# A change to a kernel

A Trainium2 kernel in raw Bass for eight cores. Each change is traced through the code before it is run; then its result is given, and at the end why.

## The inputs

From the reference program:

~~~python
kernel_name = 'mk_adj_preln_d2_adj_r2_b9fc50'
~~~

The reference program's inputs, by name, type and shape, before any split over the cores:

~~~text
x: float32 [8, 1024, 128]
adj: float32 [8, 1024, 1024]
L0_gnn_fc_w: float32 [128, 1024]
L0_gnn_fc_b: float32 [1024]
L0_gnn_q_w: float32 [128, 1]
L0_gnn_q_b: float32 [1]
L0_gnn_k_w: float32 [128, 1]
L0_gnn_k_b: float32 [1]
L0_gnn_fp_w: float32 [1024, 128]
L0_gnn_fp_b: float32 [128]
L1_gnn_w_se: float32 [3, 128]
L1_gnn_b_se: float32 [3]
L1_gnn_conv1_w: float32 [128, 128, 1]
L1_gnn_bn1_g: float32 [128]
L1_gnn_bn1_b: float32 [128]
L1_gnn_bn1_m: float32 [128]
L1_gnn_bn1_v: float32 [128]
L1_gnn_conv2_w: float32 [128, 128, 17]
L1_gnn_bn2_g: float32 [128]
L1_gnn_bn2_b: float32 [128]
L1_gnn_bn2_m: float32 [128]
L1_gnn_bn2_v: float32 [128]
L1_gnn_w_msg: float32 [128, 128]
L1_gnn_b_msg: float32 [128]
L1_gnn_w_ih: float32 [384, 256]
L1_gnn_b_ih: float32 [384]
L1_gnn_w_hh: float32 [384, 128]
L1_gnn_b_hh: float32 [384]
~~~

## The kernel

This version passes the check below. Parts that the changes do not touch are left out, as marked.

~~~python
import math
from contextlib import ExitStack
import numpy as np
import concourse.bass as bass
from concourse import mybir
F32 = mybir.dt.float32
F32R = mybir.dt.float32r
ALU = mybir.AluOpType
ACT = mybir.ActivationFunctionType
AX = mybir.AxisListType
CORES = 8
P = 128
N, D, H, S = 1024, 128, 8, 3
T = N // P
HALF = N // 2
QUARTER = N // 4
# ... lines 17 to 22 stand in the diff
HALF_SPAN = (1.0 - SLOPE) / 2
WARM_UP = (18, 4)
RING = 16
R_ROWS = 2
PARTS = ((0, 5), (5, T))
FIRST_PARTS = ((0, T // 2), (T // 2, T))
JOBS = [(0, *part) for part in FIRST_PARTS] + [(h, 0, T) for h in range(1, H - 2)] + [(h, *part) for part in PARTS for h in (H - 2, H - 1)]
JOB_OF_HEAD = [[job[0] for job in JOBS].index(h) for h in range(H)]
JOBS_DONE = (len(JOBS) - 2, len(JOBS))
ROWS_PROD, ROWS_SQ_N, ROWS_SQ_M = (0, 4), (32, 2), (64, 2)
FEATURES = 96
SIDE_ROWS = 4 * S + 4
# ... lines 35 to 40 stand in the diff
for _name, _cols in (("kq_w", 2), ("ident", P), ("fcb", H), ("qk_b", 2), ("bn", 8), ("b_gate", 6), ("b_dist", 2),
                     ("dist_scale", 2), ("minus_lo", 2), ("fp_b", D), ("b_msg", D)):
    VEC[_name] = (_at, _at + _cols)
# ... lines 44 to 51 left out
RAW_COLS = TAPS * D + 6 * D
def build(nc, x, adj_t_in, fc_t_in, fp_in, vecs_in, late_in, raw_in, out, r_dram):
    with ExitStack() as ctx:
        def sb(name, shape, dt=F32):
            return ctx.enter_context(nc.sbuf_tensor(name, shape, dt))
        def sem(name):
            return ctx.enter_context(nc.semaphore(name))
        with nc.sbuf_tensor("ring", [P, RING, N], F32) as ring, nc.sbuf_tensor("adj_t", [P, T, N], F32) as adj_t, \
# ... lines 60 to 72 stand in the diff
        h1_hi, h1_lo = sb("h1_hi", [P, T * W], F32R), sb("h1_lo", [P, T * W], F32R)
        with nc.sbuf_tensor("values2", [P, T, W], F32) as values2, nc.sbuf_tensor("values3", [P, T, W], F32) as values3:
            pass
        dist_l, dist_r = sb("dist_l", [P, T * W], F32R)[:, 0:N], sb("dist_r", [P, T * W], F32R)[:, 0:N]
        values += [values2, values3]
        with nc.sbuf_tensor("r_row0", [P, N], F32) as r_row0:
            pass
        feat = sb("feat", [P, 4 * SIDE, T], F32R)
        r_row = [r_row0, sb("r_row1", [P, N])]
        w_msg_dist, b_msg_dist = sb("w_msg_dist", [P, MSG_COLS]), sb("b_msg_dist", [P, MSG_COLS])
# ... lines 83 to 104 left out
        ones = sb("ones", [P, P])
        minus_half = sb("minus_half", [P, T])
        bn_aff = sb("bn_aff", [P, 2, 2])
        bn_tmp = sb("bn_tmp", [P, 2, 2])
        b_gate = sb("b_gate", [P, 3])
        with nc.sbuf_tensor("fc_t", [P, H, D], F32) as fc_t, nc.sbuf_tensor("fp", [P, H, D], F32) as fp:
            pass
        conv2_hi = sb("conv2_hi", [P, TAPS, D], F32R)
        conv2_lo = sb("conv2_lo", [P, TAPS, D], F32R)
        w_hh_hi = sb("w_hh_hi", [P, 3 * D], F32R)
# ... lines 115 to 125 stand in the diff
        h1 = layer1[:, 1, :].rearrange("p (t d) -> p t d", t=T)
        h1_t = layer1[:, 2, :]
        raw = layer1[:, :, :].rearrange("p k n -> p (k n)")[:, 0:RAW_COLS]
        taps_raw, ih_raw = raw[:, 0:TAPS * D], raw[:, TAPS * D:RAW_COLS]
# ... lines 130 to 142 stand in the diff
        ln = []
        for i in range(2):
# ... lines 145 to 158 left out
        banks = ctx.enter_context(nc.psum_tensor("banks", [P, 8, HALF], F32))
        def bank_pair(i):
            return banks[:, i:i + 2, :].rearrange("p c n -> p (c n)")
        o_ps = [banks[:, 0:3, :], banks[:, 3:6, :]]
        slot_b = bank_pair(6)
        q0_ps = bank_pair(1)
        w_kq_ps, bias_ps = banks[:, 5, :].rearrange("p (h c) -> p h c", h=H), banks[:, 4, 0:H]
        w_first_ps = banks[:, 0, 0:2 * D]
        kt_ps, km_ps = banks[0:H, 0, 2 * P:3 * P], banks[:, 0, 3 * P:3 * P + H]
        kqv_ps = banks[:, 3:6, 0:3 * (KQ + D)].rearrange("p b (k c) -> p b k c", k=3)
# ... lines 169 to 180 stand in the diff
                         (slice(HALF + QUARTER, N), banks[:, 1, 0:QUARTER])]
        def first_values(t):
# ... lines 183 to 198 left out
        split_hi_ready, split_ready, pads_ready = sem("split_hi_ready"), sem("split_ready"), sem("pads_ready")
# ... lines 200 to 211 left out
        z_ready, values_ready = sem("z_ready"), sem("values_ready")
        h0_hi_ready, h0_split = sem("h0_hi_ready"), sem("h0_split")
        w_val_hi_ready, w_val_split = sem("w_val_hi_ready"), sem("w_val_split")
        tile_filled, tile_used = sem("tile_filled"), sem("tile_used")
        rden_ready, head_added, y_ready = sem("rden_ready"), sem("head_added"), sem("y_ready")
        x_half_ready, y_tanh_ready, x1_ready = sem("x_half_ready"), sem("y_tanh_ready"), sem("x1_ready")
        h1_turned, h1_t_ready = sem("h1_turned"), sem("h1_t_ready")
        h1_biased_ready = sem("h1_biased_ready")
        x1_turned, x1_t_ready = sem("x1_turned"), sem("x1_t_ready")
# ... lines 221 to 224 left out
        feat_turned, dist_ready = sem("feat_turned"), sem("dist_ready")
        conv1_product, conv_raw_ready = sem("conv1_product"), sem("conv_raw_ready")
        conv_filled, conv_hi_ready, conv_lo_ready = sem("conv_filled"), sem("conv_hi_ready"), sem("conv_lo_ready")
        msg_product, msg_added, msg_ready = sem("msg_product"), sem("msg_added"), sem("msg_ready")
        dist_product, kern_ready, masked_ready = sem("dist_product"), sem("kern_ready"), sem("masked_ready")
# ... lines 230 to 235 stand in the diff
        w_hh_hi_ready, w_hh_split = sem("w_hh_hi_ready"), sem("w_hh_split")
        gate_h_product, gate_r_product = sem("gate_h_product"), sem("gate_r_product")
# ... lines 238 to 243 left out
        def block(buf, t):
            return buf[:, t * P:(t + 1) * P]
        def half(buf, i):
            return buf[:, i * HALF:(i + 1) * HALF]
        def tile_slot(j, t):
            return (T * j + t) % RING
        def token_columns(part):
            return slice(PARTS[part][0] * P, PARTS[part][1] * P)
        def pieces(part):
            a, b = PARTS[part][0] * P, PARTS[part][1] * P
# ... lines 254 to 261 stand in the diff
            return T * 2 * (h // 2) + T * (t // (T // 2)) + 2 * (t % (T // 2)) + h % 2 + 1
        blk = ctx.enter_context(nc.Block())
        def load_x(eng, part):
            span = slice(*LN_PARTS[0][part])
            eng.dma_start(x_in[:, span, :], x[:, span, :]).then_inc(x_loaded[part], 16)
        @blk.sync
        def _(sp):
# ... lines 269 to 284 left out
            for i, (cols, _) in enumerate(gate_z_pieces):
                sp.wait_ge(out_ready, i + 1)
                sp.dma_start(out[:, cols], out_t[:, cols]).then_inc(out_stored[i], 16)
# ... lines 288 to 290 left out
        def _(pool):
            pool.memset(ones[:, :], 1.0).then_inc(consts_ready, 1)
            pool.memset(minus_half[:, :], -0.5).then_inc(consts_ready, 1)
            def rstd(layer, part):
                s, span = ln[layer], slice(*LN_PARTS[layer][part])
                pool.wait_ge(s["s_mv"], part + 1)
                pool.tensor_scalar(s["var"][:, span], s["mv"][:, span, 1], EPS, None, ALU.add).then_inc(s["s_var"], 1)
# ... lines 298 to 304 left out
            pool.tensor_scalar(wq_rep[:, :], ones[:, :], w_kq[:, H:H + 1], None, ALU.mult).then_inc(wq_rep_ready, 1)
            pool.wait_ge(vecs_loaded[0], 16)
# ... lines 307 to 315 stand in the diff
            pool.tensor_scalar(feat[:, :, :], ones[:, 0:T][:, None, :].to_broadcast([P, 4 * SIDE, T]), 0.0, None, ALU.mult)\
                .then_inc(feat_clear, 1)
            pool.wait_ge(feat_clear, 1)
# ... lines 319 to 324 stand in the diff
            pool.wait_ge(h1_hi_ready, 1)
            pool.tensor_tensor(h1_lo[:, 0:N], h1_t[:, :], h1_hi[:, 0:N].bitcast(F32), ALU.subtract).then_inc(h1_split, 1)
        @blk.tensor
        def _(pe):
            pe.wait_ge(consts_ready, 1)
            for i in range(sum(WARM_UP)):
                if i == WARM_UP[0]:
                    pe.wait_ge(ln[0]["s_mv"], 2)
                pe.matmul(block(slot_b, 0), ones[:, :], ones[:, :], start=True, stop=True)
# ... lines 334 to 347 left out
            def other_value_weights():
                pe.wait_ge(values_ready, 2 * T)
# ... lines 350 to 361 left out
            def pair_values(k):
# ... lines 363 to 365 left out
                cols = slice(k // 2 * 2 * D, (k // 2 + 1) * 2 * D)
# ... lines 367 to 373 left out
            def spread_q0(i):
                cols = slice(i * N // 4, (i + 1) * N // 4)
# ... lines 376 to 415 left out
            def turn_h1(part):
                pe.wait_ge(ln[1]["s_out"], part + 1)
                if part == 0:
                    pe.wait_ge(values_ready, T * H)
                a, b = PARTS[part]
                for t in range(a, b):
                    last = pe.transpose(block(h1_turn_ps[part], t - a), h1[:, t, :], ident)
                last.then_inc(h1_turned, 1)
            def attend(j, side):
                h, first, end = JOBS[j]
                if j >= 2:
                    pe.wait_ge(head_added, j - 1)
                for t in range(T):
# ... lines 429 to 436 left out
                    last.then_inc(tile_used, 1)
# ... lines 438 to 453 left out
            def messages(part):
                pe.wait_ge(h1_t_ready, part + 1)
                for a, b, g in MSG_GROUPS[part]:
                    for t in range(a, b):
                        last = pe.matmul(msg_banks[g][:, t - a, :], block(h1_t, t), w_msg_dist[:, :], start=True, stop=True)
                    last.then_inc(msg_product, 1)
            def first_conv(part):
                if part == 1:
                    pe.wait_ge(conv_hi_ready, 1)
                project(conv1_ps, conv1_w, part, P, conv1_product)
            def turn_features(part):
                pe.wait_ge(feat_clear, 2)
                pe.wait_ge(feat_ready, part + 1)
                a, b = PARTS[part]
                for t in range(a, b):
# ... lines 469 to 491 stand in the diff
            def distances(m):
                if m == 0:
                    pe.wait_ge(dist_ready, 4)
                elif m == 1:
                    pe.wait_ge(conv_hi_ready, 2)
                else:
                    pe.wait_ge(kern_ready, m - 1)
                for i in range(2):
                    rows = slice(i * SIDE, i * SIDE + SIDE_ROWS)
                    last = pe.matmul(half(dist_ps[m % 2], i), block(dist_l, m)[rows, :], half(dist_r, i)[rows, :],
                                     start=True, stop=True)
                last.then_inc(dist_product, 1)
# ... lines 504 to 515 stand in the diff
            def from_in(g, i):
                hi, lo = ((x_conv_hi, x_conv_lo), (nmp_hi, nmp_lo))[i]
                w_hi, w_lo = w_ih_hi[:, i, g * D:(g + 1) * D], w_ih_lo[:, i, g * D:(g + 1) * D]
                return [(w_hi, hi), (w_hi, lo), (w_lo, hi)]
            def gate(slots, early, late_terms, done, by_halves=False):
                for first, group in ((True, early), (False, late_terms)):
                    if not first and group:
                        pe.wait_ge(nmp_ready, 2)
                    for i in range(2):
                        for n, (w, v) in enumerate(group):
                            ends = n == len(group) - 1 and (not first or not late_terms)
                            last = pe.matmul(slots[i], w, half(v, i), start=(first and n == 0), stop=ends,
                                             skip_group_check=True)
# ... lines 529 to 533 left out
            def halves(slot):
                return [half(slot, 0), half(slot, 1)]
            pe.wait_ge(late_loaded, 16)
            pe.wait_ge(w_msg_dist_ready, 1)
            pe.wait_ge(h1_t_ready, 1)
            pe.wait_ge(head_added, JOBS_DONE[0])
            first_conv(0)
            messages(0)
            pe.wait_ge(conv_filled, 1)
# ... lines 543 to 557 stand in the diff
            gate(halves(gate_h_ps), hidden(2), [], gate_h_product)
# ... lines 559 to 564 stand in the diff
                terms = hidden(1) + from_in(1, 0) + from_in(1, 1)
                for n, (w, v) in enumerate(terms):
                    last = pe.matmul(slot, w, v[:, cols], start=(n == 0), stop=(n == len(terms) - 1))
                last.then_inc(gate_z_product, 1)
        @blk.scalar
        def _(act):
            def copy(dst, src):
                return act.activation(dst, src, ACT.Copy)
            load_x(act, 1)
            for part, (a, b) in enumerate(LN_PARTS[0]):
                act.wait_ge(ln_shift_ready, part + 1)
                for t in range((a + b) // 2, b):
                    last = act.activation(h0[:, t, :], x_in[:, t, :], ACT.Identity, bias=ln_shift[:, t:t + 1],
                                          scale=ln[0]["rstd"][:, t:t + 1])
                last.then_inc(h0_act_ready, 1)
            act.wait_ge(kq_product, 1)
            copy(w_kq.rearrange("p (i h) -> p h i", i=2), w_kq_ps[:, :, 0:2]).then_inc(w_kq_ready, 1)
            act.wait_ge(h0_turned, 1)
            act.activation(half(h0_t, 0), half(slot_b, 0), ACT.Relu).then_inc(h0_t_ready[0], 1)
            act.wait_ge(w_product, 1)
            copy(w_val[:, 0:2, :].rearrange("p h d -> p (h d)"), w_first_ps).then_inc(w_val_ready, 1)
            act.wait_ge(q0_ready, 1)
            act.activation(half(r_row[0], 0), half(r_row[0], 0), ACT.Exp, scale=-HALF_SPAN).then_inc(r0_half_ready, 1)
            act.wait_ge(k_low_ready, 1)
            act.activation(p_col[:, :, :], k_low[:, :, :], ACT.Exp, scale=HALF_SPAN).then_inc(p_half_ready, 1)
            act.wait_ge(p_half_ready, 1)
            act.activation(p_col[:, :, :], p_col[:, :, :], ACT.Square, scale=HALF_C)
            act.activation(v_col[:, :, :], k_low[:, :, :], ACT.Exp, scale=SLOPE).then_inc(pv_ready, 1)
            act.wait_ge(pv_ready, 1)
            def scale_values(h):
                for t in range(T):
# ... lines 596 to 599 left out
                    act.activation(values[h][:, t, 0:D], first_values(t) if h == 0 else block(slot_b, t), ACT.Copy,
                                   scale=v_col[:, t, h:h + 1]).then_inc(values_ready, 1)
# ... lines 602 to 612 left out
            def query_rows():
# ... lines 614 to 616 left out
                act.activation(r_col[:, :, :], r_col[:, :, :], ACT.Square, scale=HALF_C).then_inc(r_col_ready, 1)
            def store_query_rows():
                act.wait_ge(r_turned, 1)
                copy(r_turned_sb[:, :], rt_ps).then_inc(r_turned_read, 1)
# ... lines 621 to 624 left out
            act.activation(half(r_row[0], 1), half(r_row[0], 1), ACT.Exp, scale=-HALF_SPAN).then_inc(r0_half_ready, 1)
# ... lines 626 to 628 left out
            copy(h0_hi, h0_t[:, :]).then_inc(h0_hi_ready, 1)
            for k in range(-1, H - 2):
                if k >= 0:
                    scale_pair(k)
                else:
                    act.wait_ge(ln[0]["s_out"], 2)
                    act.wait_ge(h0_act_ready, 2)
                    act.activation(y[:, :, :], h0[:, :, :], ACT.Relu).then_inc(y_ready, 1)
                    act.wait_ge(w_product, 2)
                    copy(w_val_hi, w_rest_ps).then_inc(w_val_hi_ready, 1)
                if k == 2:
                    act.wait_ge(bout_product, 1)
                    copy(b_msg_dist[:, D:MSG_COLS], b_coord_ps).then_inc(b_msg_dist_ready, 1)
                    copy(b_out[:, :], bout_ps).then_inc(b_out_ready, 1)
                    act.wait_ge(raw_loaded, 16)
                    copy(conv2_hi[:, :, :].rearrange("p k o -> p (k o)"), taps_raw).then_inc(split_hi_ready, 1)
                elif k == 3:
                    copy(w_ih_hi[:, :, :].rearrange("p i n -> p (i n)"), ih_raw).then_inc(split_hi_ready, 1)
                    act.wait_ge(late_loaded, 16)
                    copy(w_hh_hi[:, :], w_hh).then_inc(w_hh_hi_ready, 1)
            def tanh_y(part):
                act.wait_ge(head_added, JOBS_DONE[part])
                span = slice(*PARTS[part])
                act.activation(y_tanh[:, span, :], y[:, span, :], ACT.Tanh, scale=0.5).then_inc(y_tanh_ready, 1)
# ... lines 653 to 685 stand in the diff
                act.wait_ge(masked_ready, m + 1)
                copy(kern_hi[m], kern[m]).then_inc(kern_hi_ready, 1)
# ... lines 688 to 707 stand in the diff
                act.wait_ge(gate_r_product, i + 1)
                act.activation(half(r_gate, i), half(gate_r_ps, i), ACT.Tanh, bias=b_gate[:, 0:1], scale=0.5)\
                   .then_inc(r_ready, 1)
            for i in range(2):
                act.wait_ge(n_added, i + 1)
                act.activation(half(r_gate, i), half(r_gate, i), ACT.Tanh, bias=b_gate_in[:, 0, 2:3])\
                   .then_inc(n_ready, 1)
            for i, (cols, slot) in enumerate(gate_z_pieces):
                act.wait_ge(gate_z_product, i + 1)
                act.activation(z_gate[:, cols], slot, ACT.Tanh, bias=b_gate[:, 1:2], scale=0.5).then_inc(z_tanh_ready, 1)
        @blk.vector
        def _(dve):
# ... lines 720 to 803 left out
            def score_tiles(j):
                h, first, end = JOBS[j]
                cols = slice(first * P, end * P)
# ... lines 807 to 812 left out
                for t in range(T):
                    if j == 0 and t % 2 == 0:
                        dve.wait_ge(adj_loaded[t // 2], 16)
                    if T * j + t >= RING:
                        dve.wait_ge(tile_used, T * j + t + 1 - RING)
                    dve.scalar_tensor_tensor(out=ring[:, tile_slot(j, t), cols], in0=r_row[h % R_ROWS][:, cols],
                                             scalar=p_col[:, t, h:h + 1], in1=adj_t[:, t, cols], op0=ALU.max,
                                             op1=ALU.mult).then_inc(tile_filled, 1)
# ... lines 821 to 824 left out
            def add_head(j):
                h, first, end = JOBS[j]
                blocks = end - first
                dve.wait_ge(tile_used, T * (j + 1))
# ... lines 829 to 840 left out
                for i in range(blocks):
                    last = dve.scalar_tensor_tensor(out=y[:, first + i, :], in0=o_block(j, i)[:, 0:D],
                                                    scalar=rden[:, i:i + 1], in1=y[:, first + i, :], op0=ALU.mult,
# ... lines 844 to 857 stand in the diff
                dve.tensor_copy(b_gate[:, 2:3], b_gate_in[:, 1, 2:3]).then_inc(bn_step, 1)
                dve.wait_ge(bn_step, 5)
                dve.tensor_scalar(b_gate[:, :], b_gate[:, :], 0.5, None, ALU.mult).then_inc(bias_ready, 1)
                dve.tensor_scalar(b_dist_diag[:, :], ident[0:S, 0:S], b_dist[0:S, 1:2], None, ALU.mult).then_inc(b_diag_ready, 1)
                dve.wait_ge(vecs_loaded[1], 16)
                dve.tensor_copy(b_msg_dist[:, 0:D], vec("b_msg")).then_inc(b_msg_dist_ready, 1)
            def split_lo(n, lo, whole, hi):
                dve.wait_ge(split_hi_ready, n + 1)
                dve.tensor_tensor(lo, whole, hi.bitcast(F32), ALU.subtract).then_inc(split_ready, 1)
            def first_output(part):
                span = slice(*PARTS[part])
                dve.wait_ge(y_tanh_ready, part + 1)
                dve.scalar_tensor_tensor(out=x1[:, span, :], in0=y_tanh[:, span, :], scalar=0.5,
                                         in1=x_in[:, span, :], op0=ALU.mult, op1=ALU.add).then_inc(x1_ready, 1)
# ... lines 872 to 882 stand in the diff
                    dve.wait_ge(msg_product, g + 1)
                    dve.tensor_tensor(msg_dist[:, a:b, :], msg_banks[g][:, 0:b - a, :],
                                      b_msg_dist[:, None, :].to_broadcast([P, b - a, MSG_COLS]), ALU.add).then_inc(msg_added, 1)
            def features(part):
# ... lines 887 to 889 left out
                twice = s[:, None, :, :].to_broadcast([P, 2, S, n])
                dve.wait_ge(msg_added, 2 + part)
                dve.tensor_tensor(squares[:, :, a:b], s, s, ALU.mult).then_inc(squares_ready, 1)
# ... lines 893 to 911 left out
                dve.tensor_tensor(q_lo, sums, q_hi.bitcast(F32), ALU.subtract).then_inc(feat_lo_ready, 1)
                dve.wait_ge(feat_lo_ready, part + 1)
                dve.tensor_copy(feat_copies[:, :, 1, :, a:b], feat_copies[:, :, 0, :, a:b]).then_inc(feat_ready, 1)
            def rectify_messages():
                dve.wait_ge(msg_added, 3)
                dve.tensor_scalar(msg, msg, 0.0, None, ALU.max).then_inc(msg_ready, 1)
            def mask_kernel(m):
                dve.wait_ge(kern_ready, m + 1)
                dve.tensor_tensor(kern[m], kern[m], adj_t[:, m, :], ALU.mult).then_inc(masked_ready, 1)
            def split_messages():
                dve.wait_ge(msg_hi_ready, 1)
                dve.wait_ge(x1_ready, 2)
                dve.tensor_tensor(msg_lo[:, :, :], msg, msg_hi[:, :, :].bitcast(F32), ALU.subtract).then_inc(msg_split, 1)
            def split_kernel_lo(m):
# ... lines 926 to 935 stand in the diff
                                         in1=half(x_conv_hi, i).bitcast(F32), op0=ALU.max,
                                         op1=ALU.subtract).then_inc(x_conv_ready, 1)
# ... lines 938 to 943 left out
            dve.tensor_tensor(h0_lo, h0_t[:, :], h0_hi.bitcast(F32), ALU.subtract).then_inc(h0_split, 1)
            add_head(0)
            dve.wait_ge(w_val_hi_ready, 1)
            dve.tensor_tensor(w_val_lo, w_rest_ps, w_val_hi.bitcast(F32), ALU.subtract).then_inc(w_val_split, 1)
            for j in range(len(JOBS)):
# ... lines 949 to 960 left out
                elif j == JOB_OF_HEAD[2]:
                    dve.tensor_scalar(x_in[:, :, :], x_in[:, :, :], 0.5, None, ALU.add).then_inc(x_half_ready, 1)
                elif j == JOB_OF_HEAD[3]:
                    split_lo(0, conv2_lo[:, :, :].rearrange("p k o -> p (k o)"), taps_raw,
                             conv2_hi[:, :, :].rearrange("p k o -> p (k o)"))
                elif j == JOB_OF_HEAD[4]:
                    add_output_bias()
# ... lines 968 to 1003 stand in the diff
            dve.wait_ge(gh_ready, 1)
            for i in range(2):
                dve.wait_ge(r_ready, i + 1)
                dve.scalar_tensor_tensor(out=half(gh_half, i), in0=half(r_gate, i), scalar=1.0, in1=half(gh_half, i),
                                         op0=ALU.add, op1=ALU.mult).then_inc(rgh_ready, 1)
            for i in range(2):
                dve.wait_ge(gate_n_product, i + 1)
                dve.wait_ge(rgh_ready, i + 1)
                dve.tensor_tensor(half(r_gate, i), gate_n_ps[i], half(gh_half, i), ALU.add).then_inc(n_added, 1)
            for i in range(2):
                dve.wait_ge(n_ready, i + 1)
                dve.tensor_tensor(half(step, i), half(h1_t, i), half(r_gate, i), ALU.subtract).then_inc(step_ready, 1)
            dve.wait_ge(kept_ready, 1)
            for i, (cols, _) in enumerate(gate_z_pieces):
                dve.wait_ge(z_tanh_ready, i + 1)
                dve.wait_ge(step_ready, 1 if i == 0 else 2)
                dve.scalar_tensor_tensor(out=out_t[:, cols], in0=z_gate[:, cols], scalar=1.0, in1=step[:, cols],
                                         op0=ALU.subtract, op1=ALU.mult).then_inc(step_scaled, 1)
                dve.wait_ge(step_scaled, i + 1)
                dve.scalar_tensor_tensor(out=out_t[:, cols], in0=out_t[:, cols], scalar=0.5, in1=kept[:, cols],
                                         op0=ALU.mult, op1=ALU.add).then_inc(out_ready, 1)
def _side_by_side(columns, widths):
    joined = np.zeros((P, sum(widths)), np.float32)
    at = 0
# ... lines 1028 to 1031 left out
def kernel(**inputs):
# ... lines 1033 to 1044 left out
    for side, groups in enumerate(((ROWS_PROD, ROWS_SQ_M), (ROWS_PROD, ROWS_SQ_N))):
# ... lines 1046 to 1054 left out
    for side, groups in enumerate((((S, 3 * S), (64 + S, 64 + 2 * S)), ((2 * S, 4 * S), (32 + S, 32 + 2 * S)))):
# ... lines 1056 to 1072 left out
    taps = l1("conv2_w").transpose(1, 2, 0).reshape(P, TAPS * D)
# ... lines 1074 to 1090 left out
~~~

## The check

Each version is built for the chip and then run in the instruction-level simulator with its race detector on. The run must end, and the outputs must be finite and agree with the reference within bounds. A version can fail by a data race, a semaphore race, a deadlock, NaN or inf, wrong values, a read of memory that it has not written, or a refusal by the build. The simulator fills memory that was never written with NaN and refuses most reads of bytes that still belong to an earlier tile. The race detector takes semaphore waits and drains, with what follows from them, as order. Queue order serves between TensorE's matmuls and transposes, except in the row-tile case below; on another engine it does not order a compute instruction's write after an earlier compute instruction's read, whatever the distance. It also counts as data races, when nothing orders them, two engines on one PSUM bank and 32-partition quadrant, reads included; two matmuls from different row tiles of one tiling mode into one bank and quadrant; and two Pool instructions in which different Q7 cores both read or both write the same 16 partitions, the cores being counted from each operand's start partition. A wait on an engine's compute instruction covers its earlier compute instructions. Most reads of SBUF or PSUM bytes last written under another tensor's name are refused, padding included.

## Change 1, to the kernel above

~~~diff
--- before.py
+++ after.py
@@ -17,6 +17,10 @@
 W = D + 1
 TAPS = 17
 PAD = TAPS // 2
+EVEN_TAPS, ODD_TAPS = TAPS // 2 + 1, TAPS // 2
+PLANE = (N + 2 * PAD) // 2
+EDGE = PAD // 2
+WIDE = N // 4 + 2
 EPS = 1e-5
 SLOPE = 0.01
 HALF_C = math.exp(30.0)
@@ -35,6 +39,8 @@
 Q_HI, Q_LO = 4 * S + 2, 4 * S + 3
 SIDE = 32
 MSG_COLS = D + S
+FULL_TILES = (5, 6, 7)
+SPLIT_TILES = T - len(FULL_TILES)
 MSG_GROUPS = (((0, 3, 0), (3, 5, 1)), ((5, 8, 2),))
 VEC = {}
 _at = 0
@@ -60,13 +66,17 @@
                 nc.sbuf_tensor("x_in", [P, T, D], F32) as x_in, nc.sbuf_tensor("h0", [P, T, D], F32) as h0:
             pass
         kern_lo_tiles = sb("kern_lo_tiles", [P, T, N], F32R)
-        sb("ring_rest", [P, RING - T, N])
+        tap_sum_lo = sb("tap_sum_lo", [P, ODD_TAPS, D], F32R)
+        sb("ring_rest", [P, RING - T - 2, N])
+        tap_sum_hi = sb("tap_sum_hi", [P, ODD_TAPS, D], F32R)
         kern_hi_tiles = sb("kern_hi_tiles", [P, T, N], F32R)
         msg_lo = sb("msg_lo", [P, T, D], F32R)
         msg_hi = sb("msg_hi", [P, T, D], F32R)
         h0_t = sb("h0_t", [P, N])
         x_conv_hi = sb("x_conv_hi", [P, N], F32R)
-        y = sb("y", [P, T, D])
+        with nc.sbuf_tensor("y", [P, T, D], F32) as y:
+            pass
+        pair_hi, pair_lo = sb("pair_hi", [P, PLANE], F32R), sb("pair_lo", [P, PLANE], F32R)
         with nc.sbuf_tensor("values0", [P, T, W], F32) as values0, nc.sbuf_tensor("values1", [P, T, W], F32) as values1:
             pass
         values = [values0, values1]
@@ -115,11 +125,12 @@
         w_hh_lo = sb("w_hh_lo", [P, 3 * D], F32R)
         w_ih_hi = sb("w_ih_hi", [P, 2, 3 * D], F32R)
         w_ih_lo = sb("w_ih_lo", [P, 2, 3 * D], F32R)
-        conv_hi = sb("conv_hi", [P, N + 2 * PAD], F32R)
-        conv_lo = sb("conv_lo", [P, N + 2 * PAD], F32R)
+        conv_hi = sb("conv_hi", [P, 2, PLANE], F32R)
+        conv_lo = sb("conv_lo", [P, 2, PLANE], F32R)
+        bn_minus = sb("bn_minus", [P, 1])
         nmp_hi, nmp_lo = dist_l, dist_r
         x_conv_lo = sb("x_conv_lo", [P, N], F32R)
-        h0_hi, h0_lo = conv_hi[:, PAD:PAD + N], conv_lo[:, PAD:PAD + N]
+        h0_hi, h0_lo = (buf.rearrange("p e i -> p (e i)")[:, 0:N] for buf in (conv_hi, conv_lo))
         w_val_hi, w_val_lo = x_conv_hi[:, 0:(H - 2) * D], x_conv_lo[:, 0:(H - 2) * D]
         layer1 = sb("layer1", [P, 3, N])
         x1 = layer1[:, 0, :].rearrange("p (t d) -> p t d", t=T)
@@ -130,13 +141,18 @@
         kern = [ring[:, m, :] for m in range(T)]
         msg_dist = ring[:, 12:14, :].rearrange("p k n -> p (k n)")[:, 0:T * MSG_COLS].rearrange("p (t c) -> p t c", t=T)
         msg, coords = msg_dist[:, :, 0:D], msg_dist[:, :, D:MSG_COLS].rearrange("p t c -> p c t")
-        squares, sq = ring[:, 8, 0:S * T].rearrange("p (c t) -> p c t", c=S), ring[:, 8, S * T:(S + 1) * T]
+        sums_at = ring[:, 13, N - (S + 1) * T:N]
+        squares, sq = sums_at[:, 0:S * T].rearrange("p (c t) -> p c t", c=S), sums_at[:, S * T:(S + 1) * T]
+        tap_sum = h0_t.rearrange("p (k o) -> p k o", o=D)
+        taps = taps_raw.rearrange("p (k o) -> p k o", o=D)
         feat_l, feat_r = feat[:, 0:SIDE_ROWS, :], feat[:, 2 * SIDE:2 * SIDE + SIDE_ROWS, :]
         feat_copies = feat.rearrange("p (s k r) t -> p s k r t", s=2, k=2)[:, :, :, 0:SIDE_ROWS, :]
         kern_hi = [kern_hi_tiles[:, m, :] for m in range(T)]
         kern_lo = [kern_lo_tiles[:, m, :] for m in range(T)]
-        conv_raw, h1_biased, x1_t = ring[:, 9, :], ring[:, 10, :], ring[:, 11, :]
-        x_conv = ring[:, 14, :]
+        conv_raw = ring[:, 9, :].rearrange("p (e i) -> p e i", e=2)
+        h1_biased, x1_t = ring[:, 10, :].rearrange("p (f e i) -> p f e i", f=2, e=2), ring[:, 11, :]
+        x_conv, pair_raw = ring[:, 14, :], ring[:, 14, HALF:N]
+        conv_part = [ring[:, 13, 0:HALF].rearrange("p (e i) -> p e i", e=2), ring[:, 12, 0:HALF].rearrange("p (e i) -> p e i", e=2)]
         r_gate, gh_half, z_gate = ring[:, 12, :], ring[:, 13, :], ring[:, 15, :]
         step, kept = ring[:, 0, :], ring[:, 1, :]
         out_t = ring[:, 2, :]
@@ -169,12 +185,13 @@
         rt_ps = banks[0:H * T, 5, 3 * P:4 * P]
         w_rest_ps, bout_ps = slot_b[:, 0:(H - 2) * D], slot_b[:, (H - 2) * D:(H - 1) * D]
         b_coord_ps = slot_b[:, (H - 1) * D:(H - 1) * D + S]
-        h1_turn_ps = [banks[:, 6:8, :].rearrange("p c n -> p (c n)")[:, 0:5 * P], banks[:, 0, 0:3 * P]]
-        conv1_ps, turned_ps = bank_pair(4), [bank_pair(1), banks[:, 6, :]]
-        msg_banks = [banks[:, b, 0:3 * MSG_COLS].rearrange("p (k c) -> p k c", k=3) for b in (6, 7, 0)]
-        conv2_ps = [banks[:, 3, :], banks[:, 0, :]]
+        h1_turn_ps = [banks[:, 6:8, :].rearrange("p c n -> p (c n)")[:, 0:5 * P], banks[:, 2, 0:3 * P]]
+        conv1_ps, turned_ps = bank_pair(4), [bank_pair(6), banks[:, 1, :]]
+        msg_banks = [banks[:, b, 0:3 * MSG_COLS].rearrange("p (k c) -> p k c", k=3) for b in (6, 7, 2)]
+        sums_ps = [banks[:, b, :].rearrange("p (e i) -> p e i", e=2) for b in (3, 6)]
+        odd_ps = [banks[:, b, 0:WIDE] for b in (0, 7)]
         dist_ps = [bank_pair(1), bank_pair(4)]
-        x1_turn_ps, nmp_ps = bank_pair(6), bank_pair(6)
+        x1_turn_ps, nmp_ps = bank_pair(6), [banks[:, 3, :], banks[:, 0, :]]
         gate_h_ps, gate_r_ps = bank_pair(1), bank_pair(4)
         gate_n_ps = [banks[:, 0, :], banks[:, 3, :]]
         gate_z_pieces = [(slice(0, HALF), banks[:, 6, :]), (slice(HALF, HALF + QUARTER), banks[:, 7, 0:QUARTER]),
@@ -230,6 +247,9 @@
         msg_hi_ready, msg_split = sem("msg_hi_ready"), sem("msg_split")
         kern_hi_ready, kern_split = sem("kern_hi_ready"), sem("kern_split")
         nmp_product, nmp_hi_ready, nmp_ready = sem("nmp_product"), sem("nmp_hi_ready"), sem("nmp_ready")
+        tap_sum_ready, tap_sum_hi_ready, tap_sum_split = sem("tap_sum_ready"), sem("tap_sum_hi_ready"), sem("tap_sum_split")
+        pair_ready, pair_hi_ready, pair_split = sem("pair_ready"), sem("pair_hi_ready"), sem("pair_split")
+        conv_mixed = sem("conv_mixed")
         conv2_product, conv2_added = sem("conv2_product"), sem("conv2_added")
         x_conv_hi_ready, x_conv_ready = sem("x_conv_hi_ready"), sem("x_conv_ready")
         h1_hi_ready, h1_split = sem("h1_hi_ready"), sem("h1_split")
@@ -254,8 +274,7 @@
             cuts = [a] + [c for c in (HALF,) if a < c < b] + [b]
             return [slice(c, d) for c, d in zip(cuts, cuts[1:])]
         LN_PARTS = (((0, 4), (4, T)), PARTS)
-        LATE_TAPS = 8
-        DIST_TAPS = (0, 2, 5, 7, 10, 12, 15)
+        DIST_STEPS = (12, 15, 30, 41, 53, 72)
         def values_done(h, t):
             if h < 2:
                 return T * h + t + 1
@@ -307,9 +326,17 @@
             pool.tensor_scalar(bn_tmp[:, :, 0], bn[:, :, 3], EPS, None, ALU.add).then_inc(bn_step, 1)
             pool.wait_ge(bn_step, 1)
             pool.tensor_tensor(bn_tmp[:, :, 1], bn_tmp[:, :, 0], minus_half[:, 0:2], ALU.pow).then_inc(bn_step, 1)
+            def clear(part):
+                return pool.tensor_scalar(part, ones[:, 0:2 * EDGE].rearrange("p (e i) -> p e i", e=2) if len(part.shape) == 3
+                                          else ones[:, 0:EDGE], 0.0, None, ALU.mult)
             pool.wait_ge(late_loaded, 16)
             pool.tensor_copy(w_msg_dist[:, 0:D], w_msg)
             pool.tensor_copy(w_msg_dist[:, D:MSG_COLS], w_dist[:, 0:S]).then_inc(w_msg_dist_ready, 1)
+            pool.wait_ge(values_ready, T * H)
+            for buf in (conv_hi, conv_lo):
+                clear(buf[:, :, 0:EDGE])
+                last = clear(buf[:, :, PLANE - EDGE:PLANE])
+            last.then_inc(pads_ready, 1)
             rstd(1, 0)
             pool.wait_ge(tile_filled, T * JOBS_DONE[0])
             pool.wait_ge(tile_filled, T * len(JOBS))
@@ -319,6 +346,11 @@
             pool.tensor_scalar(feat_l[:, Q_HI - 2:Q_HI, :], ones[:, 0:T][:, None, :].to_broadcast([P, 2, T]), -0.5, None, ALU.mult)
             pool.tensor_scalar(feat_r[:, Q_HI:Q_LO + 1, :], ones[:, 0:T][:, None, :].to_broadcast([P, 2, T]), -0.5, None, ALU.mult)\
                 .then_inc(feat_clear, 1)
+            pool.wait_ge(y_tanh_ready, 2)
+            for buf in (pair_hi, pair_lo):
+                clear(buf[:, 0:EDGE])
+                last = clear(buf[:, PLANE - EDGE:PLANE])
+            last.then_inc(pads_ready, 1)
             rstd(1, 1)
             pool.wait_ge(h1_t_ready, 2)
             pool.tensor_copy(h1_hi[:, 0:N], h1_t[:, :]).then_inc(h1_hi_ready, 1)
@@ -469,23 +501,44 @@
                     last = pe.transpose(block(turned_ps[part], t - a), feat.bitcast(F32)[:, :, t], ident)
                 last.then_inc(feat_turned, 1)
             def convolve(i, side):
-                for k in range(TAPS):
-                    for work in side.get(k, ()):
+                at, odd_at = i * QUARTER, (-1, QUARTER - 2)[i]
+                even, mixed, odd = sums_ps[i][:, 0, :], sums_ps[i][:, 1, :], odd_ps[i]
+                def product(n, ps, w, v, first=False):
+                    for work in side.get(n, ()):
                         work()
-                    at = slice(i * HALF + k, i * HALF + k + HALF)
-                    for n, (w, v) in enumerate(((conv2_hi, conv_hi), (conv2_lo, conv_hi), (conv2_hi, conv_lo))):
-                        if n == 2 and i == 0 and k < LATE_TAPS:
-                            continue
-                        last = pe.matmul(conv2_ps[i], w[:, k, :], v[:, at], start=(k == 0 and n == 0),
-                                         stop=(k == TAPS - 1 and n == 2))
-                    if i == 0 and k == LATE_TAPS - 1:
-                        pe.wait_ge(conv_lo_ready, 1)
-                        for k_late in range(LATE_TAPS):
-                            pe.matmul(conv2_ps[i], conv2_hi[:, k_late, :], conv_lo[:, k_late:k_late + HALF],
-                                      start=False, stop=False, skip_group_check=True)
+                    return pe.matmul(ps, w, v, start=first, stop=False, skip_group_check=True)
+                n = 0
+                for j in range(EVEN_TAPS):
+                    for w in (conv2_hi, conv2_lo):
+                        product(n, even, w[:, 2 * j, :], conv_hi[:, 0, at + j:at + j + QUARTER], n == 0)
+                        n += 1
+                for j in range(1, ODD_TAPS + 1):
+                    for w in (conv2_hi, conv2_lo):
+                        product(n, odd, w[:, 2 * j - 1, :], conv_hi[:, 1, odd_at + j:odd_at + j + WIDE], n == 2 * EVEN_TAPS)
+                        n += 1
+                pe.wait_ge(conv_lo_ready, i + 1)
+                for j in range(EVEN_TAPS):
+                    product(n, even, conv2_hi[:, 2 * j, :], conv_lo[:, 0, at + j:at + j + QUARTER])
+                    n += 1
+                for j in range(1, ODD_TAPS + 1):
+                    product(n, odd, conv2_hi[:, 2 * j - 1, :], conv_lo[:, 1, odd_at + j:odd_at + j + WIDE])
+                    n += 1
+                pe.wait_ge(pads_ready, 2)
+                pe.wait_ge(tap_sum_split, 1)
+                pe.wait_ge(pair_hi_ready, i + 1)
+                for j in range(EVEN_TAPS):
+                    for hi in (True, False):
+                        w = (conv2_hi if hi else conv2_lo)[:, 0, :] if j == 0 else (tap_sum_hi if hi else tap_sum_lo)[:, j - 1, :]
+                        product(n, mixed, w, pair_hi[:, at + j:at + j + QUARTER])
+                        n += 1
+                pe.wait_ge(pair_split, i + 1)
+                for j in range(EVEN_TAPS):
+                    w = conv2_hi[:, 0, :] if j == 0 else tap_sum_hi[:, j - 1, :]
+                    last = product(n, mixed, w, pair_lo[:, at + j:at + j + QUARTER])
+                    n += 1
                 last.then_inc(conv2_product, 1)
             def turn_x1():
-                pe.wait_ge(dist_ready, 4)
+                pe.wait_ge(conv2_added, 2)
                 for t in range(T):
                     last = pe.transpose(block(x1_turn_ps, t), x1[:, t, :], ident)
                 last.then_inc(x1_turned, 1)
@@ -504,12 +557,16 @@
             def pass_messages(m):
                 if m == 0:
                     pe.wait_ge(msg_split, 1)
-                    pe.wait_ge(x1_t_ready, 1)
-                pe.wait_ge(kern_split, m + 1)
-                terms = ((msg_hi, kern_hi), (msg_lo, kern_hi), (msg_hi, kern_lo))
+                    pe.wait_ge(conv2_added, 1)
+                if m in FULL_TILES:
+                    pe.wait_ge(masked_ready, m + 1)
+                    terms = ((msg, kern),)
+                else:
+                    pe.wait_ge(kern_split, m + 1)
+                    terms = ((msg_hi, kern_hi), (msg_lo, kern_hi), (msg_hi, kern_lo))
                 for i in range(2):
                     for n, (sent, tiles) in enumerate(terms):
-                        last = pe.matmul(half(nmp_ps, i), sent[:, m, :], half(tiles[m], i), start=(m == 0 and n == 0),
+                        last = pe.matmul(nmp_ps[i], sent[:, m, :], half(tiles[m], i), start=(m == 0 and n == 0),
                                          stop=(m == T - 1 and n == len(terms) - 1), skip_group_check=True)
                 if m == T - 1:
                     last.then_inc(nmp_product, 1)
@@ -543,15 +600,17 @@
             pe.wait_ge(split_ready, 2)
             pe.wait_ge(pads_ready, 1)
             pe.wait_ge(head_added, JOBS_DONE[1])
-            convolve(0, {8: [lambda: turn_h1(1)], 10: [lambda: messages(1)], 11: [lambda: turn_features(0), lambda: first_conv(1)],
-                         14: [lambda: turn_features(1)]})
-            turn_x1()
-            pe.wait_ge(conv_lo_ready, 2)
-            convolve(1, {k: [lambda m=m: distances(m)] for m, k in enumerate(DIST_TAPS)})
+            convolve(0, {46: [lambda: turn_h1(1)], 58: [lambda: messages(1)],
+                         68: [lambda: turn_features(0), lambda: first_conv(1)]})
+            turn_features(1)
+            pe.wait_ge(conv_filled, 2)
+            convolve(1, {n: [lambda m=m: distances(m)] for m, n in enumerate(DIST_STEPS)})
             for m in range(T):
                 pass_messages(m)
-                if m == 0:
-                    distances(T - 1)
+                if m < T - len(DIST_STEPS):
+                    distances(m + len(DIST_STEPS))
+                if m == 4:
+                    turn_x1()
             pe.wait_ge(kern_ready, T)
             pe.wait_ge(w_hh_split, 1)
             pe.wait_ge(h1_split, 1)
@@ -559,6 +618,7 @@
             pe.wait_ge(x_conv_ready, 2)
             gate(halves(gate_r_ps), hidden(0) + from_in(0, 0), from_in(0, 1), gate_r_product, by_halves=True)
             gate(gate_n_ps, from_in(2, 0), from_in(2, 1), gate_n_product, by_halves=True)
+            pe.wait_ge(x1_t_ready, 1)
             for i, (cols, slot) in enumerate(gate_z_pieces):
                 if i == 2:
                     pe.wait_ge(gh_ready, 1)
@@ -653,33 +713,45 @@
             def copy_h1_t(part):
                 act.wait_ge(h1_turned, part + 1)
                 act.activation(h1_t[:, token_columns(part)], h1_turn_ps[part], ACT.Relu).then_inc(h1_t_ready, 1)
+            def conv_input(part, buf, at):
+                cols = token_columns(part)
+                return act.activation(buf[:, :, at + cols.start // 2:at + cols.stop // 2],
+                                      conv1_ps[:, cols].rearrange("p (i e) -> p e i", e=2), ACT.Relu,
+                                      bias=bn_aff[:, 0, 1:2], scale=bn_aff[:, 0, 0:1])
             def conv_input_hi(part):
-                cols = token_columns(part)
                 act.wait_ge(conv1_product, part + 1)
-                act.activation(conv_hi[:, PAD + cols.start:PAD + cols.stop], conv1_ps[:, cols], ACT.Relu,
-                               bias=bn_aff[:, 0, 1:2], scale=bn_aff[:, 0, 0:1]).then_inc(conv_filled, 1)
+                act.wait_ge(pads_ready, 1)
+                conv_input(part, conv_hi, EDGE).then_inc(conv_filled, 1)
             def conv_input_raw(part):
-                cols = token_columns(part)
-                act.activation(conv_raw[:, cols], conv1_ps[:, cols], ACT.Relu, bias=bn_aff[:, 0, 1:2],
-                               scale=bn_aff[:, 0, 0:1]).then_inc(conv_hi_ready, 1)
+                conv_input(part, conv_raw, 0).then_inc(conv_hi_ready, 1)
+            def split_pairs_hi(part):
+                a, b = token_columns(part).start // 2, token_columns(part).stop // 2
+                act.wait_ge(pair_ready, part + 1)
+                copy(pair_hi[:, EDGE + a:EDGE + b], pair_raw[:, a:b]).then_inc(pair_hi_ready, 1)
             def copy_features(part):
                 cols = token_columns(part)
                 act.wait_ge(feat_turned, part + 1)
                 for side, buf in enumerate((dist_l, dist_r)):
                     copy(buf[0:2 * SIDE, cols], turned_ps[part][side * 2 * SIDE:(side + 1) * 2 * SIDE, 0:cols.stop - cols.start]).then_inc(dist_ready, 1)
             tanh_y(0)
+            act.wait_ge(tap_sum_ready, 1)
+            act.wait_ge(tile_used, T * (len(JOBS) - 1))
+            copy(tap_sum_hi[:, :, :], tap_sum).then_inc(tap_sum_hi_ready, 1)
             copy_h1_t(0)
             act.wait_ge(bias_ready, 2)
             conv_input_hi(0)
             tanh_y(1)
             conv_input_raw(0)
+            split_pairs_hi(0)
             copy_h1_t(1)
+            act.wait_ge(h1_t_ready, 2)
+            act.activation(h1_biased[:, :, :, :], h1_t.rearrange("p (f i e) -> p f e i", f=2, e=2), ACT.Identity,
+                           bias=bn_aff[:, 1, 1:2]).then_inc(h1_biased_ready, 1)
             copy_features(0)
             conv_input_hi(1)
             conv_input_raw(1)
             copy_features(1)
-            act.wait_ge(h1_t_ready, 2)
-            act.activation(h1_biased[:, :], h1_t[:, :], ACT.Identity, bias=bn_aff[:, 1, 1:2]).then_inc(h1_biased_ready, 1)
+            split_pairs_hi(1)
             act.wait_ge(msg_ready, 1)
             copy(msg_hi[:, :, :], msg).then_inc(msg_hi_ready, 1)
             def split_kernel_hi(m):
@@ -688,20 +760,19 @@
             def conv_hi_part(i):
                 act.wait_ge(conv2_added, i + 1)
                 act.activation(half(x_conv_hi, i), half(x_conv, i), ACT.Relu).then_inc(x_conv_hi_ready, 1)
-            act.wait_ge(x1_turned, 1)
-            copy(x1_t[:, :], x1_turn_ps).then_inc(x1_t_ready, 1)
             for m in range(T):
                 act.wait_ge(dist_product, m + 1)
                 act.activation(kern[m], dist_ps[m % 2], ACT.Exp, scale=2.0).then_inc(kern_ready, 1)
-                if m > 0:
+                if 0 < m <= SPLIT_TILES:
                     split_kernel_hi(m - 1)
                 if m == 1:
                     conv_hi_part(0)
-            split_kernel_hi(T - 1)
             conv_hi_part(1)
+            act.wait_ge(x1_turned, 1)
+            copy(x1_t[:, :], x1_turn_ps).then_inc(x1_t_ready, 1)
             act.wait_ge(nmp_product, 1)
             for i in range(2):
-                copy(half(nmp_hi, i), half(nmp_ps, i)).then_inc(nmp_hi_ready, 1)
+                copy(half(nmp_hi, i), nmp_ps[i]).then_inc(nmp_hi_ready, 1)
             act.wait_ge(gate_h_product, 1)
             act.activation(gh_half[:, :], gate_h_ps, ACT.Identity, bias=b_gate[:, 2:3], scale=0.5).then_inc(gh_ready, 1)
             for i in range(2):
@@ -844,14 +915,11 @@
                                                     op1=ALU.add)
                 last.then_inc(head_added, 1)
             def late_biases():
-                for buf in (conv_hi, conv_lo):
-                    for at in (0, PAD + N):
-                        last = dve.tensor_scalar(buf[:, at:at + PAD], ones[:, 0:PAD], 0.0, None, ALU.mult)
-                last.then_inc(pads_ready, 1)
                 dve.wait_ge(bn_step, 2)
                 dve.tensor_tensor(bn_aff[:, :, 0], bn[:, :, 0], bn_tmp[:, :, 1], ALU.mult).then_inc(bn_step, 1)
                 dve.wait_ge(bn_step, 3)
                 dve.tensor_tensor(bn_tmp[:, :, 0], bn[:, :, 2], bn_aff[:, :, 0], ALU.mult).then_inc(bn_step, 1)
+                dve.tensor_scalar(bn_minus[:, :], bn_aff[:, 1, 0:1], -1.0, None, ALU.mult)
                 dve.wait_ge(bn_step, 4)
                 dve.tensor_tensor(bn_aff[:, :, 1], bn[:, :, 1], bn_tmp[:, :, 0], ALU.subtract).then_inc(bias_ready, 1)
                 dve.tensor_tensor(b_gate[:, 0:2], b_gate_in[:, 0, 0:2], b_gate_in[:, 1, 0:2], ALU.add)
@@ -872,11 +940,27 @@
                 dve.wait_ge(x1_ready, part + 1)
                 moments(1, x1, part)
             def split_conv_in(part):
-                cols = token_columns(part)
-                padded = slice(PAD + cols.start, PAD + cols.stop)
+                cols = slice(token_columns(part).start // 2, token_columns(part).stop // 2)
+                padded = slice(EDGE + cols.start, EDGE + cols.stop)
                 dve.wait_ge(conv_hi_ready, part + 1)
-                dve.tensor_tensor(conv_lo[:, padded], conv_raw[:, cols], conv_hi[:, padded].bitcast(F32),
+                dve.wait_ge(pads_ready, 1)
+                dve.tensor_tensor(pair_raw[:, cols], conv_raw[:, 0, cols], conv_raw[:, 1, cols], ALU.add)\
+                   .then_inc(pair_ready, 1)
+                dve.tensor_tensor(conv_lo[:, :, padded], conv_raw[:, :, cols], conv_hi[:, :, padded].bitcast(F32),
                                   ALU.subtract).then_inc(conv_lo_ready, 1)
+            def split_pairs_lo(part):
+                cols = slice(token_columns(part).start // 2, token_columns(part).stop // 2)
+                padded = slice(EDGE + cols.start, EDGE + cols.stop)
+                dve.wait_ge(pair_hi_ready, part + 1)
+                dve.tensor_tensor(pair_lo[:, padded], pair_raw[:, cols], pair_hi[:, padded].bitcast(F32), ALU.subtract)\
+                   .then_inc(pair_split, 1)
+            def sum_taps():
+                dve.wait_ge(values_ready, T * H)
+                dve.tensor_tensor(tap_sum, taps[:, 2:TAPS:2, :], taps[:, 1:TAPS:2, :], ALU.add).then_inc(tap_sum_ready, 1)
+            def split_tap_sums():
+                dve.wait_ge(tap_sum_hi_ready, 1)
+                dve.tensor_tensor(tap_sum_lo[:, :, :], tap_sum, tap_sum_hi[:, :, :].bitcast(F32), ALU.subtract)\
+                   .then_inc(tap_sum_split, 1)
             def messages(part):
                 dve.wait_ge(b_msg_dist_ready, 2)
                 for a, b, g in MSG_GROUPS[part]:
@@ -926,10 +1010,22 @@
                 dve.wait_ge(kern_hi_ready, m + 1)
                 dve.tensor_tensor(kern_lo[m], kern[m], kern_hi[m].bitcast(F32), ALU.subtract).then_inc(kern_split, 1)
             def conv_add(i):
+                scale, minus = bn_aff[:, 1, 0:1], bn_minus[:, 0:1]
+                odd = odd_ps[i]
+                x_even, x_odd = (half(x_conv, i).rearrange("p (i e) -> p e i", e=2)[:, e, :] for e in range(2))
+                part = conv_part[i]
                 dve.wait_ge(conv2_product, i + 1)
                 dve.wait_ge(h1_biased_ready, 1)
-                dve.scalar_tensor_tensor(out=half(x_conv, i), in0=conv2_ps[i], scalar=bn_aff[:, 1, 0:1],
-                                         in1=half(h1_biased, i), op0=ALU.mult, op1=ALU.add).then_inc(conv2_added, 1)
+                dve.scalar_tensor_tensor(out=part, in0=sums_ps[i], scalar=scale, in1=h1_biased[:, i], op0=ALU.mult,
+                                         op1=ALU.add).then_inc(conv_mixed, 1)
+                dve.wait_ge(conv_mixed, 2 * i + 1)
+                dve.scalar_tensor_tensor(out=part[:, 1, :], in0=sums_ps[i][:, 0, :], scalar=minus, in1=part[:, 1, :],
+                                         op0=ALU.mult, op1=ALU.add).then_inc(conv_mixed, 1)
+                dve.scalar_tensor_tensor(out=x_even, in0=odd[:, i:i + QUARTER], scalar=scale, in1=part[:, 0, :],
+                                         op0=ALU.mult, op1=ALU.add)
+                dve.wait_ge(conv_mixed, 2 * i + 2)
+                dve.scalar_tensor_tensor(out=x_odd, in0=odd[:, i + 1:i + 1 + QUARTER], scalar=minus, in1=part[:, 1, :],
+                                         op0=ALU.mult, op1=ALU.add).then_inc(conv2_added, 1)
             def conv_lo_part(i):
                 dve.wait_ge(x_conv_hi_ready, i + 1)
                 dve.scalar_tensor_tensor(out=half(x_conv_lo, i), in0=half(x_conv, i), scalar=0.0,
@@ -968,36 +1064,42 @@
                     split_lo(1, w_ih_lo[:, :, :].rearrange("p i n -> p (i n)"), ih_raw,
                              w_ih_hi[:, :, :].rearrange("p i n -> p (i n)"))
                 elif j == JOB_OF_HEAD[5]:
+                    sum_taps()
                     dve.wait_ge(w_hh_hi_ready, 1)
                     dve.tensor_tensor(w_hh_lo[:, :], w_hh, w_hh_hi[:, :].bitcast(F32), ALU.subtract).then_inc(w_hh_split, 1)
                 elif j == JOBS_DONE[0] - 1:
                     dve.wait_ge(x_half_ready, 1)
                     first_output(0)
                     normalise(1, x1, h1, 0)
+                elif j == JOBS_DONE[0]:
+                    split_tap_sums()
             first_output(1)
             split_conv_in(0)
             messages(0)
             normalise(1, x1, h1, 1)
+            split_pairs_lo(0)
             features(0)
             messages(1)
             features(1)
             split_conv_in(1)
             rectify_messages()
             conv_add(0)
+            split_pairs_lo(1)
+            split_messages()
             mask_kernel(0)
-            split_messages()
+            conv_lo_part(0)
             mask_kernel(1)
             split_kernel_lo(0)
-            conv_lo_part(0)
             for m in range(2, T):
                 mask_kernel(m)
-                split_kernel_lo(m - 1)
-            split_kernel_lo(T - 1)
-            conv_add(1)
-            conv_lo_part(1)
+                if m - 1 < SPLIT_TILES:
+                    split_kernel_lo(m - 1)
+                if m == 4:
+                    conv_add(1)
+                    conv_lo_part(1)
             for i in range(2):
                 dve.wait_ge(nmp_hi_ready, i + 1)
-                dve.tensor_tensor(half(nmp_lo, i), half(nmp_ps, i), half(nmp_hi, i).bitcast(F32), ALU.subtract)\
+                dve.tensor_tensor(half(nmp_lo, i), nmp_ps[i], half(nmp_hi, i).bitcast(F32), ALU.subtract)\
                    .then_inc(nmp_ready, 1)
             dve.wait_ge(x1_t_ready, 1)
             dve.tensor_tensor(kept[:, :], h1_t[:, :], x1_t[:, :], ALU.add).then_inc(kept_ready, 1)
~~~

### Trace

1. Hunks in order.
- Constants: EVEN_TAPS 9, ODD_TAPS 8, PLANE 520, EDGE 4, WIDE 258, FULL_TILES (5,6,7), SPLIT_TILES 5.
- Ring area: `tap_sum_lo` goes into row 8 and `tap_sum_hi` into row 15. `pair_hi`/`pair_lo` replace `y`.
- `conv_hi`/`conv_lo` become two planes; `bn_minus` is new; `h0_hi`/`h0_lo` are flat views.
- Ring views: `squares` moves to the end of row 13; `conv_raw` and `h1_biased` are re-viewed; `pair_raw` is row 14 upper half; `conv_part` takes row 13 and row 12 lower halves.
- PSUM: `h1_turn_ps`, `turned_ps`, `msg_banks`, `sums_ps` (3,6), `odd_ps` (0,7), `nmp_ps` (3,0).
- Semaphores: seven new ones. DIST_STEPS replaces the tap tables.
- Pool: clears the pads in two places.
- PE: new `convolve`, later `turn_x1`, fp32 message tiles, reordered driver.
- ACT: split pairs, tap sums, reordered copies.
- DVE: pads removed, `bn_minus`, tap sums, pair splits, four-part `conv_add`, new order.

2. Is the algebra right? With plane e holding x[2i+e] at i+4, the even output is E[i]+B[i-1], where B[i] sums w[2j-1]·plane1[i+j]. The odd output is mixed−E[i]−B[i]. For i=0, odd_at=-1, so column c holds B[c-1]; `odd[:, i:i + QUARTER]` gives B[i-1] and `odd[:, i + 1:...]` gives B[i]. For i=1, column c holds B[254+c]; slices from 1 and 2 give B[255+u] and B[256+u]. Right. Bounds: the largest end is 254+8+258=520=PLANE, and 256+8+256=520. Tap sums pair taps 2..16 with 1..15, eight each, filling `h0_t` exactly (8×128).

3. Steps inside `convolve`: n runs 0–17 even, 18–33 odd, 34–42 and 43–50 low parts, 51–68 mixed, 69–77 pair_lo, so every side key (46, 58, 68; 12…72) is met. Each of the three accumulators starts once. But does the mixed accumulator start with `first`? Its first product has start=False and shares the bank with `even`, whose n=0 start cleared the whole bank's bits on all four quadrants. The Trainium skill's PSUM page says that a matmul without first_mm overwrites where the bit is clear. Columns 256–511 are clear, so the first mixed product overwrites. The odd bank is started at n=18. Closed.

4. Pads. Pool waits `values_ready, T * H` before clearing `conv_hi`/`conv_lo`, whose flat 0:1024 held `h0_hi`/`h0_lo`; the value matmuls precede those scalings. ACT waits `pads_ready, 1` before filling. The pair pads wait for `y_tanh_ready, 2`, which is the last printed ACT read of `y`; PE waits `pads_ready, 2` before the mixed products. Closed.

5. Tap sums. `sum_taps` writes `h0_t` after `values_ready` 64. At j=6 this needs the last pair's values; the PE lines that issue them are left out. `tap_sum_hi` (row 15) waits `tile_used` 80: jobs 0–9 are used, and job 10 sits in slots 0–7. Row 8 (`tap_sum_lo`) follows `tap_sum_hi_ready`. No overlap is seen.

6. Waits around the convolutions. convolve(0) needs conv_lo 1, pair_hi 1 and pair_split 1. DVE gives them in split_conv_in(0) and split_pairs_lo(0), the latter after normalise(1,..,1), which needs Pool's rstd(1,1), itself after the pads. Side work at 58 needs h1_t 2; ACT's copy follows split_pairs_hi(0) and turn_h1(1) at 46. In convolve(1), distances(5) at n=72 needs kern_ready 4; ACT m=3 needs masked 3, and DVE masks 0–4 before `conv_add(1)`. No cycle appears.

7. Banks. turned_ps[0] uses 6–7 after msg groups 0 and 1 are read (feat_ready 1 comes after msg_added 2). convolve(1) starts in 6 and 7 after `conv_filled, 2`, an ACT instruction later than copy_features(0). distances(0) uses 1–2 after dist_ready 4. nmp bank 3 follows conv2_added 1. Closed.

8. Ring rows of `conv_part`. `msg_dist` is `ring[:, 12:14, :]` flattened, 0 to T*MSG_COLS. MSG_COLS=128+3=131, so 8×131=1048 columns: all of row 12 and row 13 columns 0–23. Tile 7 begins at 917; its message part ends at 1045, so `msg[:, 7, 107:128]` lies in row 13, columns 0–20. `conv_part[0]` is `ring[:, 13, 0:HALF]`, columns 0–511. The two share bytes. Is every read of msg finished before conv_add(0) writes there?

9. Readers of msg: ACT's `copy(msg_hi[:, :, :], msg)` after `msg_ready`; DVE's `split_messages`; and PE's pass_messages(5..7) through `terms = ((msg, kern),)`. DVE's order is `rectify_messages()`, `conv_add(0)`, `split_pairs_lo(1)`, `split_messages()`. conv_add(0)'s first write to `part` waits only for `conv2_product` 1 and `h1_biased_ready` 1.

10. Does either wait imply the ACT copy? `h1_biased_ready` is raised on ACT before copy_features(0), ahead of the msg copy. `conv2_product` 1 comes from PE's convolve(0), whose waits (among them conv_lo 1, pads 2, tap_sum_split, pair_hi 1, pair_split 1, and its side work on h1_t 2 and feat_ready 1) all concern things before that copy. The only wait for `msg_hi_ready` on DVE is in `split_messages`, after conv_add(0). So ACT's read of row 13 columns 0–20 and DVE's write to them are unordered, a race on every build. The copy even follows `split_pairs_hi(1)` on ACT, so it is late.

11. Even when the copy wins, `split_messages` afterwards reads the overwritten tile 7, and pass_messages(7) multiplies raw `msg[:, 7, :]` whose last 21 columns hold convolution sums. Values would be wrong too, but the race comes at an earlier access. conv_part[1], row 12 columns 0–511, covers tiles 0–3 only; those are already split and are not read raw, since FULL_TILES start at 655.

12. Other moves: `squares` at row 13 columns 992–1023 misses both. `x_conv` upper half overwrites `pair_raw` only after conv2_product 2, which required pair_split 2. `kept` waits `x1_t_ready`, raised late. fp32 matmuls read `kern` and `msg` under the name ring, last written under that name.

13. Weighing: the collision of `conv_part[0]` with the 24-column spill of `msg_dist` into row 13 is met first and holds on every schedule, as an ACT read against a DVE write with no wait between. Wrong values for message tile 7 rank behind it. The forecast is a data race reported by the detector.

Verdict before the run: it fails with a data race (chance of passing: 4 in 100).

### Result

The version failed with a data race.

~~~text
RaceCondition: Single-core race (core 0)
WRITE(ring) without proper synchronization with prior op WRITE(ring) which is DVE instruction #295, but this WRITE is only synchronized with DVE instructions through #291.
Prior Instruction I-2096 : DVE TensorScalarPtr wait:S[msg_added]>=3 out=[dt.float32@ring_set+12288:[[16384, 128], [131, 8], [1, 128]]] in=[dt.float32@ring_set+12288:[[16384, 128], [131, 8], [1, 128]], 0] op0=AluOpType.max reverse0=False op1=AluOpType.bypass reverse1=False apply_transpose=False is_tensor_scalar_addr=False is_scalar_tensor_tensor=False is_tensor_tensor_scan=False negate_second_output=False  update:S[msg_ready]++1
Current Instruction I-2099 : DVE TensorScalarPtr wait:S[h1_biased_ready]>=1 out=[dt.float32@ring_set+13312:[[16384, 128], [1, 512]]] in=[dt.float32@banks_set+1536:[[4096, 128], [1, 512]], dt.float32@bn_aff_set+2:[[4, 128], [1, 1]], dt.float32@ring_set+10240:[[16384, 128], [1, 512]]] op0=AluOpType.mult reverse0=False op1=AluOpType.add reverse1=False apply_transpose=False is_tensor_scalar_addr=False is_scalar_tensor_tensor=True is_tensor_tensor_scan=False negate_second_output=False  update:S[conv_mixed]++1
~~~

## Trying a fix

Step 8 found the shared bytes. The prior write, `rectify_messages`, runs from 12288 to 13332; the current one, `conv_add(0)`, starts at 13312. The detector names this DVE write pair (#295, synchronized through #291) instead of step 10's ACT read. Disjoint columns cure both, and step 11's values.

~~~diff
--- before.py
+++ after.py
@@ -153,5 +153,7 @@
         h1_biased, x1_t = ring[:, 10, :].rearrange("p (f e i) -> p f e i", f=2, e=2), ring[:, 11, :]
         x_conv, pair_raw = ring[:, 14, :], ring[:, 14, HALF:N]
-        conv_part = [ring[:, 13, 0:HALF].rearrange("p (e i) -> p e i", e=2), ring[:, 12, 0:HALF].rearrange("p (e i) -> p e i", e=2)]
+        msg_end = T * MSG_COLS - N
+        conv_part = [ring[:, 13, msg_end:msg_end + HALF].rearrange("p (e i) -> p e i", e=2),
+                     ring[:, 12, 0:HALF].rearrange("p (e i) -> p e i", e=2)]
         r_gate, gh_half, z_gate = ring[:, 12, :], ring[:, 13, :], ring[:, 15, :]
         step, kept = ring[:, 0, :], ring[:, 1, :]
~~~

`conv_part[0]` takes columns 24 to 535 of row 13, past the last message column 23 and below `squares` at 992. `gh_half` comes after both conv_adds. `conv_part[1]` stays below tile 5 and follows `split_messages` through `kern_hi_ready`. No space or semaphore count changes. The risk left is a second fault in the later order of the tail, which the first run never reached. Chance of passing: 85 in 100.

The patched version passed the check.

The run confirms that with `conv_part[0]` in columns 24 to 535 the check passes; the patched version was not run on a chip. The patch cures the fault, adds no wait and gives up no part of the change. `conv_part[1]` needs no mending: it still lies over message tiles 0 to 3, and `split_messages` is finished before `conv_add(1)`. The forecast's second fault did not show.

## Why change 1 failed

Writes to the same bytes by two DVE instructions need a wait or an explicit drain between them; that queue order there does not serve comes from the check and the message. Before the change `conv_add` wrote only row 14 and left the message columns in row 13 alone.

A chip would be harmed too, by the code (not run): PE waits for `conv2_added` 1 before `pass_messages`, so tile 7 would take convolution sums even if the two DVE writes land in order.

The trace in hindsight. Step 8 decided it: its 1048 columns, tile 7 at 917 and overlap in columns 0–20 all recount correctly. Step 13 is false in "as an ACT read against a DVE write" being met first: the reported pair is two DVE writes. Step 9 lists only "Readers of msg" and omits the in-place write by `rectify_messages`. Step 3 is false in "Each of the three accumulators starts once": only the even and odd ones get `first`, and the mixed one relies on the cleared bits, as the step then says. Step 6 asks more than needed in "ACT m=3 needs masked 3": that pass waits for it in `split_kernel_hi(2)`, but its Exp comes earlier, so `kern_ready` 4 needs only masked 2. Step 6 is false in "DVE gives them" for pair_hi: `pair_hi_ready` is raised on ACT by `split_pairs_hi(0)`, after DVE's `pair_ready`. The ACT race of step 10 is unordered in the code too, but the message does not name it. Step 11's wrong values are gone in the patched version, since `conv_part[0]` no longer touches tile 7. Step 5 left open when the unprinted PE lines issue the last values; the patched version keeps that code and ends, so it causes no deadlock.

To carry over. When a scratch view is placed in a row of a shared ring, compute the last element of every flattened neighbour that may spill into that row, and look for a wait from its last write, including same-engine in-place writes, as well as from its reads.
